# A change to a kernel

A Trainium2 kernel in raw Bass. Each change is traced through the code before it is run; then its result is given, and at the end why.

## The inputs

From the reference program:

~~~python
kernel_name = 'mk_decoder_preln_d2_seqx_r8_70d41b'
~~~

The reference program's inputs, by name, type and shape:

~~~text
x: float32 [64, 128, 128]
ctx_1024: float32 [64, 77, 128]
mask_BxS2_ik0: int32 [64, 77]
L0_attn_w_qkv: float32 [384, 128]
L0_attn_b_qkv: float32 [384]
L0_attn_w_out: float32 [128, 128]
L0_attn_b_out: float32 [128]
L0_xattn_ln_g: float32 [128]
L0_xattn_ln_b: float32 [128]
L0_xattn_Wq: float32 [128, 1024]
L0_xattn_Wkv: float32 [128, 2048]
L0_xattn_Wm: float32 [128, 1024]
L0_xattn_Wo: float32 [1024, 128]
L0_xattn_bo: float32 [128]
L0_ffn_router_w: float32 [8, 128]
L0_ffn_w1: float32 [8, 128, 512]
L0_ffn_b1: float32 [8, 512]
L0_ffn_w2: float32 [8, 512, 128]
L0_ffn_b2: float32 [8, 128]
L1_attn_W1: float32 [128, 512]
L1_attn_b1: float32 [512]
L1_attn_W2: float32 [128, 128]
L1_attn_b2: float32 [128]
L1_attn_gamma: float32 [128]
L1_attn_beta: float32 [128]
L1_xattn_Wq: float32 [128, 128]
L1_xattn_bq: float32 [128]
L1_xattn_Wk: float32 [128, 128]
L1_xattn_bk: float32 [128]
L1_xattn_Wv: float32 [128, 128]
L1_xattn_bv: float32 [128]
L1_xattn_Wo: float32 [128, 128]
L1_xattn_bo: float32 [128]
L1_ffn_w_gate: float32 [352, 128]
L1_ffn_w_up: float32 [352, 128]
L1_ffn_w_down: float32 [128, 352]
~~~

## The kernel

This version passes the check below. Parts that the changes do not touch are left out, as marked.

~~~python
from contextlib import ExitStack
import numpy as np
import concourse.bass as bass
from concourse import mybir
F32 = mybir.dt.float32
BF16 = mybir.dt.bfloat16
I32 = mybir.dt.int32
U32 = mybir.dt.uint32
ALU = mybir.AluOpType
ACT = mybir.ActivationFunctionType
AX = mybir.AxisListType
B, S, D = 64, 128, 128
# ... lines 13 to 18 left out
E, FF = 8, 512
CAP = -(-3 * B * S // (2 * E))
# ... lines 21 to 25 left out
def due(value):
    return not isinstance(value, int) or value > 0
def inside(b):
    return not isinstance(b, int) or 0 <= b < B
# ... lines 30 to 45 left out
def over_sequences(eng, step, n=B, head=2, tail=2):
    for b in range(head):
        step(b, b % 2, False)
    with eng.Fori(head // 2, (n - tail) // 2) as j:
# ... lines 50 to 53 left out
def over_sequences_and_ends(eng, step, before, after, head=2, tail=6):
    for b in range(-before, head):
        step(b, b % 2)
    with eng.Fori(head // 2, (B - tail) // 2) as j:
# ... lines 58 to 61 left out
def over_fours(eng, step, n, head, tail):
    for b in range(head):
        step(b, b % 4)
    with eng.Fori(head // 4, (n - tail) // 4) as j:
# ... lines 66 to 119 left out
def stage_causal_attention(nc, X, w, consts, tiles, later, rest, rest_loaded):
    with ExitStack() as ctx:
# ... lines 122 to 152 left out
        with nc.Block() as block:
# ... lines 154 to 192 left out
                def transposes(b, g):
                    pe.wait_ge(pn_made, 4 * b + g + 1)
                    if g == 0 and due(b):
                        pe.wait_ge(prT_act, 3 * b)
                    if g == 1 and due(b):
                        pe.wait_ge(prT_dve, b)
                    if g > 1:
                        pe.wait_ge(prT_act, 3 * b + g - 1)
                    for u in range(NU):
                        last = pe.transpose(tr[:, g % 2, 128 * u:128 * u + 128], pn[:, g, u], consts.ident[:])
                    last.then_inc(tr_made, 1)
# ... lines 204 to 247 left out
            def _(dve):
# ... lines 249 to 304 left out
                def step(b, p, last):
# ... lines 306 to 328 left out
                    if isinstance(b, int) and b == 1:
# ... lines 330 to 356 left out
            def _(act):
                def copy_xT(b):
                    if due(b):
                        act.wait_ge(proj_made, b)
                    if due(b):
                        act.wait_ge(v_made, b)
                    act.wait_ge(xT_made, b + 1)
                    act.activation(xT[:], p_xT, ACT.Copy).then_inc(xT_copied, 1)
# ... lines 365 to 379 left out
                def step(b, p, last):
# ... lines 381 to 383 left out
                    if inside(b + 2):
                        copy_xT(b + 2)
                    copy_probs(b, p, 1)
                    copy_probs(b, p, 2)
                copy_xT(0)
                copy_xT(1)
# ... lines 390 to 428 left out
def memory_attention_weights(mem, w):
# ... lines 430 to 436 left out
    rwT = mem.sbuf("rwT", [128, E])
    tri = mem.sbuf("tri", [128, 128])
    rank = mem.sbuf("rank", [128, E])
    base = mem.sbuf("base", [128, E])
# ... lines 441 to 449 left out
def stage_memory_attention(nc, X, w, consts, tiles):
    KN = S + CK
    NJ = 4
    with ExitStack() as ctx:
# ... lines 454 to 464 left out
        minus = mem.sbuf("minus", [128, 2, E])
        least = mem.sbuf("least", [128, 2])
        hit = mem.sbuf("hit", [128, 2, E])
# ... lines 468 to 471 left out
        one_hot = mem.sbuf("one_hot", [128, 2, E], BF16)
        both = mem.sbuf("both", [128, E])
        earlier = mem.sbuf("earlier", [128, E], BF16)
        place = mem.sbuf("place", [128, 2, E])
        chosen_base = mem.sbuf("chosen_base", [128, 2, E])
# ... lines 477 to 535 left out
        with nc.Block() as block:
            @block.sync
            def _(sp):
# ... lines 539 to 546 left out
                with sp.Fori(1, B // 2) as j:
                    load(j)
            @block.tensor
            def _(pe):
# ... lines 551 to 554 left out
                def router_logits(n, dst):
                    if due(n):
                        pe.wait_ge(pj_copied, n)
                    for i in range(2):
                        last = pe.matmul(dst[:, E * i:E * i + E], rT[:, i], rwT[:], start=True, stop=True)
                    return last
                def count(s, dst):
# ... lines 562 to 565 left out
                    pe.matmul(dst[:, 0:2 * E], ones_bf[:], earlier[:].unsqueeze(1).broadcast_to([128, 2, E]), start=True,
                              stop=False)
                    pe.matmul(dst[:, E:2 * E], ones_bf[:], one_hot[:, 0], start=False, stop=False)
                    return pe.matmul(dst[:, 0:2 * E], tri_bf[:], one_hot[:].rearrange("p i e -> p (i e)"), start=False,
                                     stop=True)
                def project(b, p, k):
# ... lines 572 to 588 left out
                    elif kind == "mk":
# ... lines 590 to 592 left out
                    elif kind == "v":
                        last = pe.matmul(dst, xT[:], wv[:, c], start=True, stop=True)
                    elif kind == "rT":
                        last = transpose_choice(b - 3 + c, c, dst)
                    elif kind == "lg":
                        last = router_logits(n, dst)
                    elif kind == "place":
                        last = count(b - 5, dst)
                    elif kind == "mv":
# ... lines 602 to 621 left out
                def transposes(b, j, i):
                    m = 2 * (NJ * b + j) + i
                    pe.wait_ge(normed, m + 1)
                    if due(m):
                        pe.wait_ge(prT_made, m)
                    for h in range(2):
                        for t in range(2):
                            o = 256 * h + 128 * t
                            last = pe.transpose(tr[:, o:o + 128], pn[:, j % 2, 2 * i + h, 128 * t:128 * t + 128],
                                                consts.ident[:])
                    last.then_inc(tr_made, 1)
# ... lines 633 to 654 left out
                def step(b, p, _):
                    first, last = isinstance(b, int) and b == 0, isinstance(b, int) and b == B - 1
                    for j in range(NJ):
# ... lines 658 to 661 left out
                        elif j == 1:
# ... lines 663 to 665 left out
                        elif not first:
# ... lines 667 to 669 left out
                        elif not last:
# ... lines 671 to 680 left out
                def after(i):
# ... lines 682 to 686 left out
                    elif i in (1, 5):
# ... lines 688 to 700 left out
            def _(dve):
# ... lines 702 to 750 left out
                def choose_best(s):
                    n = 4 * s
                    per_token = lambda t: t[:].unsqueeze(2).broadcast_to([128, 2, E])
                    per_expert = lambda t: t[:].unsqueeze(1).broadcast_to([128, 2, E])
# ... lines 755 to 763 left out
                def choose(s):
                    n = 4 * s
                    per_token = lambda t: t[:].unsqueeze(2).broadcast_to([128, 2, E])
                    per_expert = lambda t: t[:].unsqueeze(1).broadcast_to([128, 2, E])
# ... lines 768 to 800 left out
                def between_copies(b, p, j):
                    last = isinstance(b, int) and b == B - 1
                    ahead = not isinstance(b, int) or b + 2 < B
                    from_step = lambda n: not isinstance(b, int) or b >= n
# ... lines 805 to 832 left out
                def step(b, p, _):
                    last = isinstance(b, int) and b == B - 1
                    ahead = not isinstance(b, int) or b + 2 < B
                    for j in range(NJ):
# ... lines 837 to 853 left out
                        elif not last:
# ... lines 855 to 901 left out
            def _(act):
                def copy_route(kind, c, src, b):
                    if kind == "rT":
                        return act.activation(rT[:, c], src[:, 0:128], ACT.Copy, scale=-1.0)
                    src = src[:, 0:2 * E].rearrange("p (i e) -> p i e", i=2)
# ... lines 907 to 923 left out
                def copy_projection(b, p, k):
# ... lines 925 to 940 left out
                    elif kind == "q":
                        op = act.activation(q[:, p, 4 * c:4 * c + 4], src.rearrange("p (i q) -> p i q", i=4), ACT.Copy,
                                            scale=-XD ** -0.5)
                    elif kind == "k":
                        op = act.activation(kT[:, p, 4 * c:4 * c + 4, 0:S], src.rearrange("p (i q) -> p i q", i=4),
                                            ACT.Copy)
                    elif kind == "mk":
                        op = act.activation(ck[:, 2 * c:2 * c + 2].rearrange("p i r k -> p (i r k)"),
                                            src[:, 0:4 * CK], ACT.Copy)
                    elif kind in ("rT", "lg", "place"):
                        op = copy_route(kind, c, src, b)
                    elif kind == "v":
# ... lines 953 to 973 left out
                def step(b, p, _):
                    last = isinstance(b, int) and b == B - 1
                    routed = not isinstance(b, int) or b >= 3
                    for j in range(NJ):
# ... lines 978 to 984 left out
                        elif j == 1:
# ... lines 986 to 990 left out
                        elif not (isinstance(b, int) and b == 0):
# ... lines 992 to 1010 left out
            def _(pool):
# ... lines 1012 to 1030 left out
                def add_bias(b):
                    pool.wait_ge(ln.xn_done, b + 1)
                    pool.tensor_tensor(X[:, b], X[:, b], bo[:], ALU.add).then_inc(bo_added, 1)
                def route_norm(b, p):
                    pool.wait_ge(r_moments, b + 1)
                    pool.tensor_tensor(r_var[:, p:p + 1], r_mv[:, p, 1:2], consts.eps[:, 0:1], ALU.add)\
                        .then_inc(r_eps_added, 1)
                    pool.wait_ge(r_eps_added, b + 1)
                    if due(b - 1):
                        pool.wait_ge(XN_done, b - 1)
                    pool.tensor_tensor(r_rstd[:, p:p + 1], r_var[:, p:p + 1], consts.minus_half[:, 0:1], ALU.pow)\
                        .then_inc(r_rstd_done, 1)
                def scatter(src, h):
                    for i in range(2):
                        n = 2 * h + i
                        pool.indirect_dma_start(out=buf, out_offset=bass.IndirectOffsetOnAxis(ap=put[:, n:n + 1], axis=0),
                                                in_=src[:, i], in_offset=None, bounds_check=E * CAP - 1,
                                                oob_is_err=False).then_inc(scattered, 16)
                def keep(s):
                    pool.wait_ge(XN_done, s + 2)
                    if due(s):
                        pool.wait_ge(scattered, 16 * s)
                    for i in range(2):
                        pool.tensor_tensor(kept_XN[:, i], XN[:, i], ones[:], ALU.mult).then_inc(XN_kept, 1)
                def step(b, p, _):
                    from_step = lambda n: p == 0 and (not isinstance(b, int) or b >= n)
                    if from_step(6):
                        pool.wait_ge(placing, 3 * b - 12)
                        pool.wait_ge(XN_kept, b - 4)
                    add_bias(b)
                    if from_step(6):
                        scatter(kept_XN, 0)
                    if not isinstance(b, int) or b + 2 < B:
                        both_norms(b + 2, p)
                    if from_step(4):
                        keep(b - 4)
                    if isinstance(b, int) and b == B - 1:
                        pool.wait_ge(placing, 3 * B - 12)
                        pool.wait_ge(XN_kept, B - 4)
                        scatter(kept_XN, 0)
                    if inside(b - 1):
                        route_norm(b - 1, 1 - p)
                both_norms(0, 0)
                both_norms(1, 1)
                pool.wait_ge(buf_zeroed, 16 * rows.shape[0])
                over_sequences(pool, step, **steps)
                pool.wait_ge(placing, 3 * B - 6)
                scatter(XN[:, 0:2], 1)
                route_norm(B - 1, 1)
                pool.wait_ge(placing, 3 * B)
                scatter(XN[:, 2:4], 2)
                pool.wait_ge(scattered, 16 * B)
def no_weights(mem, w):
    return (), []
def stage_experts(nc, X, w, consts, tiles):
    T = 4
    G = CAP // (128 * T)
    buf, answers = w["scratch_x"], w["scratch_y"]
    NF = FF // 128
    with ExitStack() as ctx:
        mem = Memory(nc, ctx, "e")
        w1 = mem.sbuf("w1", [128, 2, FF])
        w2 = mem.sbuf("w2", [128, 2, NF, 128])
        b1 = mem.sbuf("b1", [128, 2, NF])
        b2 = mem.sbuf("b2", [128, 2, 128])
        xr = mem.sbuf("xr", [128, 2, T, 128])
        xT = mem.sbuf("xT", [128, 2, 512])
        hT = mem.sbuf("hT", [128, 2, NF, 512])
        yr = mem.sbuf("yr", [128, 2, T, 128])
        px = mem.psum("px", [128, 2, 512])
        ph = mem.psum("ph", [128, 4, 512])
        py = mem.psum("py", [128, 2, 512])
        w_loaded = [mem.sem("w_loaded0"), mem.sem("w_loaded1")]
        x_loaded = [mem.sem("x_loaded0"), mem.sem("x_loaded1")]
        xT_made, xT_copied = mem.sem("xT_made"), mem.sem("xT_copied")
        h_made, h_done = mem.sem("h_made"), mem.sem("h_done")
        y_made, y_done = mem.sem("y_made"), mem.sem("y_done")
        stored = [mem.sem("stored0"), mem.sem("stored1")]
        N = 2 * G
        tiles = lambda t: t.rearrange("(g t p) d -> g p t d", t=T, p=128)
# ... lines 1111 to 1118 stand in the diff
                def body(j):
                    for r in range(2):
                        e = 2 * j + r
                        if due(N * (j - 1) + G * (r + 1)):
                            sp.wait_ge(y_made, N * (j - 1) + G * (r + 1))
                        if due(N * (j - 1) + G * (r + 1)):
                            sp.wait_ge(y_done, N * (j - 1) + G * (r + 1))
                        sp.dma_start(w1[:, r], w["e_w1"][e]).then_inc(w_loaded[r], 16)
                        sp.dma_start(w2[:, r], w["e_w2"][e].rearrange("(f p) d -> p f d", p=128))\
                            .then_inc(w_loaded[r], 16)
                        sp.dma_start(b1[:, r], w["e_b1"][e]).then_inc(w_loaded[r], 16)
                        sp.dma_start(b2[:, r], w["e_b2"][e].unsqueeze(0).broadcast_to([128, D])).then_inc(w_loaded[r], 16)
                        for g in range(G):
                            k = G * r + g
                            n = N * j + k
# ... lines 1134 to 1140 stand in the diff
                    sp.dma_start(y_rows[n], yr[:, ring]).then_inc(stored[ring], 16)
                over_pairs(sp, body)
                store(N * E // 2 - 2, 0)
                store(N * E // 2 - 1, 1)
                for s in stored:
                    sp.wait_ge(s, 16 * (E // 2) * G)
            @block.tensor
            def _(pe):
                def transposes(j, k):
                    n = N * j + k
                    if due(16 * (G * j + k // 2 + 1)):
                        pe.wait_ge(x_loaded[k % 2], 16 * (G * j + k // 2 + 1))
                    if due(n - 1):
                        pe.wait_ge(xT_copied, n - 1)
                    for t in range(T):
                        last = pe.transpose(px[:, k % 2, 128 * t:128 * t + 128], xr[:, k % 2, t], consts.ident[:])
                    last.then_inc(xT_made, 1)
                def up(j, k):
                    n = N * j + k
                    r = k // G
                    if k % G == 0:
                        if due(64 * (j + 1)):
                            pe.wait_ge(w_loaded[r], 64 * (j + 1))
                    pe.wait_ge(xT_copied, n + 1)
                    for f in range(NF):
                        if due(NF * (n - 1) + f + 1):
                            pe.wait_ge(h_done, NF * (n - 1) + f + 1)
                        pe.matmul(ph[:, f], w1[:, r, 128 * f:128 * f + 128], xT[:, k % 2], start=True, stop=True)\
                            .then_inc(h_made, 1)
                def down(j, k):
                    n = N * j + k
                    r = (k // G) % 2
                    if due(n - 1):
                        pe.wait_ge(y_done, n - 1)
                    pe.wait_ge(h_done, NF * n + NF)
                    for t in range(T):
                        for f in range(NF):
                            last = pe.matmul(py[:, k % 2, 128 * t:128 * t + 128], hT[:, k % 2, f, 128 * t:128 * t + 128],
                                             w2[:, r, f], start=f == 0, stop=f == NF - 1)
# ... lines 1180 to 1191 stand in the diff
            def _(act):
                def body(j):
                    for k in range(N):
                        n = N * j + k
                        r = k // G
                        if due(n - 1):
                            act.wait_ge(y_made, n - 1)
                        if k % G == 0:
                            if due(64 * (j + 1)):
                                act.wait_ge(w_loaded[r], 64 * (j + 1))
                        for f in range(NF):
                            act.wait_ge(h_made, NF * n + f + 1)
                            act.activation(hT[:, k % 2, f], ph[:, f], ACT.Gelu, bias=b1[:, r, f:f + 1])\
                                .then_inc(h_done, 1)
                over_pairs(act, body)
            @block.vector
            def _(dve):
                def copy_xT(j, k):
                    if due(NF * (N * j + k - 1)):
                        dve.wait_ge(h_made, NF * (N * j + k - 1))
                    dve.wait_ge(xT_made, N * j + k + 1)
                    dve.tensor_copy(xT[:, k % 2], px[:, k % 2]).then_inc(xT_copied, 1)
                def add_bias(j, k):
                    n = N * j + k
                    if due(16 * (G * j + k // 2)):
                        dve.wait_ge(stored[k % 2], 16 * (G * j + k // 2))
                    dve.wait_ge(y_made, n + 1)
                    dve.tensor_tensor(yr[:, k % 2], py[:, k % 2].rearrange("p (t d) -> p t d", t=T),
                                      b2[:, k // G].unsqueeze(1).broadcast_to([128, T, 128]), ALU.add)\
# ... lines 1221 to 1231 stand in the diff
    w1 = mem.sbuf("w1", [128, 4, 128])
    w2 = mem.sbuf("w2", [128, 128])
    b2 = mem.sbuf("b2", [128, 128])
    gain = mem.sbuf("gain", [128, 2])
    rows = mem.sbuf("rows", [128, 256])
    ones = mem.sbuf("ones", [128, 640])
    part = mem.sbuf("part", [128, 3])
    own = mem.sbuf("own", [128, NU])
    loads = [(w1[:].rearrange("p a b -> p (a b)"), w["d_w1"]), (w2[:], w["d_w2"]), (b2[:], bcast(w["d_b2"])),
            (gain[:], w["d_gain"]), (rows[:], w["d_rows"]), (ones[:], w["d_ones"]), (part[:], w["d_part"]),
            (own[:], w["d_own"])]
    return (w1, w2, b2, gain, rows, ones, part, own), loads
def stage_silu_attention(nc, X, w, consts, tiles):
    answers = w["scratch_y"]
    AHEAD = 5
    LEAD = 4
    with ExitStack() as ctx:
        mem = Memory(nc, ctx, "d")
        w1, w2, b2, gain, rows, ones, part, own = tiles
        parts = mem.sbuf("parts", [128, 3, 256], BF16)
        rest = mem.sbuf("rest", [128, 256])
        biases = mem.sbuf("biases", [128, 640], BF16)
        mean_of = mem.sbuf("mean_of", [128, 128])
        w2g = mem.sbuf("w2g", [128, 128])
        beta = mem.sbuf("beta", [128, 128])
        w2c = mem.sbuf("w2c", [128, 128])
        const = mem.sbuf("const", [128, 128])
        xT = mem.sbuf("xT", [128, 2, 128])
        qku = mem.sbuf("qku", [128, 4, 3, 128])
        vx = mem.sbuf("vx", [128, 4, NU, 128])
        qx = mem.sbuf("qx", [128, 2, NU, 128])
        at = mem.sbuf("at", [128, 2, NG, NU, 128])
        zT = mem.sbuf("zT", [128, 128])
        xn = mem.sbuf("xn", [128, 2, 128])
        x_stats = mem.sbuf("x_stats", [128, 2, 6])
        z_stats = mem.sbuf("z_stats", [128, 2, 6])
        mv = mem.sbuf("mean_var", [128, 2, 2, 2])
        var_eps = mem.sbuf("var_eps", [128, 2, 2])
        rstd = mem.sbuf("rstd", [128, 2, 2])
        early = mem.sbuf("early", [128, AHEAD, D])
        got = mem.sbuf("got", [128, 4, D])
        index = mem.sbuf("index", [128, 4], U32)
        sc = mem.psum("sc", [128, NG, 512])
        pq = mem.psum("pq", [128, 512])
        po = mem.psum("po", [128, 512])
        px = mem.psum("px", [128, 512])
        pz = mem.psum("pz", [128, 512])
        p_v, p_qku, p_z, p_y = pq[:, 0:128], pq[:, 128:512], pz[:, 0:128], pz[:, 128:256]
        prepared, folded = mem.sem("prepared"), mem.sem("folded")
        gain_spread, zeroed = mem.sem("gain_spread"), mem.sem("zeroed")
        early_fetched = [mem.sem(f"early_fetched{n}") for n in range(AHEAD)]
        fetched = [mem.sem(f"fetched{n}") for n in range(4)]
        index_made, combined = mem.sem("index_made"), mem.sem("combined")
        x_seen, z_seen, moments_done = mem.sem("x_seen"), mem.sem("z_seen"), mem.sem("moments_done")
        eps_added, rstd_done, xn_done = mem.sem("eps_added"), mem.sem("rstd_done"), mem.sem("xn_done")
        xT_made, xT_copied, proj_made = mem.sem("xT_made"), mem.sem("xT_copied"), mem.sem("proj_made")
        qk_acted, vx_made, qx_made = mem.sem("qk_acted"), mem.sem("vx_made"), mem.sem("qx_made")
        scored, at_made, pv_made = mem.sem("scored"), mem.sem("at_made"), mem.sem("pv_made")
        zT_made, y_made = mem.sem("zT_made"), mem.sem("y_made")
        const_added, y_added = mem.sem("const_added"), mem.sem("y_added")
        steps = dict(n=B + 2, head=4, tail=10)
        with nc.Block() as block:
            @block.tensor
            def _(pe):
                def transpose_x(b, p):
                    pe.wait_ge(xn_done, b + 1)
                    if due(b):
                        pe.wait_ge(xT_copied, b)
                    pe.transpose(px[:, 0:128], xn[:, p], consts.ident[:]).then_inc(xT_made, 1)
                def project(b, p):
                    if due(b):
                        pe.wait_ge(vx_made, b)
                    pe.matmul(pq[:], biases[:, 0:128], biases[:, 128:640], start=True, stop=False)
                    pe.wait_ge(xT_copied, b + 1)
                    pe.matmul(p_v, xT[:, p], w1[:, 1], start=False, stop=False)
                    for n, k in enumerate((2, 3, 0)):
                        last = pe.matmul(pq[:, 128 * n + 128:128 * n + 256], w1[:, k], xT[:, p], start=False, stop=n == 2)
                    last.then_inc(proj_made, 1)
                def score(b, r):
                    if due(b):
# ... lines 1312 to 1356 left out
            def _(act):
                def copy_xT(b, p):
                    if due(b - 1):
                        act.wait_ge(proj_made, b - 1)
                    act.wait_ge(xT_made, b + 1)
                    act.activation(xT[:, p], px[:, 0:128], ACT.Copy).then_inc(xT_copied, 1)
# ... lines 1363 to 1382 left out
                def step(b, r):
# ... lines 1384 to 1386 left out
                    if inside(b + 2):
                        copy_xT(b + 2, r % 2)
# ... lines 1389 to 1394 left out
                copy_xT(0, 0)
                activate(0, 0)
                spread_values(0, 0)
                copy_xT(1, 1)
# ... lines 1399 to 1506 left out
            def _(pool):
# ... lines 1508 to 1510 left out
                def fetch(b, dst, offset, sem):
                    pool.indirect_dma_start(out=dst, out_offset=None, in_=answers,
                                            in_offset=bass.IndirectOffsetOnAxis(ap=offset, axis=0),
                                            bounds_check=E * CAP - 1, oob_is_err=False).then_inc(sem, 16)
# ... lines 1515 to 1552 left out
def stage_context_attention(nc, X, w, consts, tiles):
    KP = 96
    with ExitStack() as ctx:
# ... lines 1556 to 1591 left out
        with nc.Block() as block:
# ... lines 1593 to 1633 left out
                def transposes(b, g):
                    copied = prT_dve if g % 2 else prT_act
                    pe.wait_ge(pn_made, 4 * b + g + 1)
                    if due(2 * b + g // 2):
                        pe.wait_ge(copied, 2 * b + g // 2)
                    for u in range(NU):
                        last = pe.transpose(tr[0:KP, g % 2, 128 * u:128 * u + 128], pn[:, g, u], consts.ident[:])
                    last.then_inc(tr_made, 1)
# ... lines 1642 to 1783 left out
            def _(act):
                def copy_xT(b):
                    if due(b):
                        act.wait_ge(proj_made, b)
                    act.wait_ge(xT_made, b + 1)
                    act.activation(xT[:], p_xT, ACT.Copy).then_inc(xT_copied, 1)
# ... lines 1790 to 1804 left out
                def step(b, p):
                    if inside(b - 1):
                        copy_even(b - 1, 1 - p, 0)
                    if inside(b + 1):
                        copy_xT(b + 1)
# ... lines 1810 to 1916 left out
def fp4_round(eng, f, b, p, q_read):
    if due(b):
        eng.wait_ge(f.q_done, b)
    eng.wait_ge(f.sum_done, b + 1)
    eng.tensor_tensor(f.rounded[:], f.sum[:, p], f.magic[:, p], ALU.subtract).then_inc(f.round_done, 1)
    if due(b - 1):
        eng.wait_ge(q_read, b - 1)
    eng.wait_ge(f.round_done, b + 1)
    eng.tensor_tensor(blocks(f.q[:, p]), blocks(f.rounded[:]), per_block(f.scale[:, p]), ALU.mult)\
# ... lines 1926 to 1932 left out
def stage_fp4_ffn(nc, X, w, consts, tiles):
    with ExitStack() as ctx:
# ... lines 1935 to 1947 left out
        py = mem.psum("py", [128, 512])
# ... lines 1949 to 1964 left out
        with nc.Block() as block:
# ... lines 1966 to 2014 left out
            def _(act):
# ... lines 2016 to 2021 left out
                def copy_xT(b):
                    if due(b):
                        act.wait_ge(gu_made, b)
                    act.wait_ge(xT_made, b + 1)
                    act.activation(xT[:], pm, ACT.Copy).then_inc(xT_copied, 1)
# ... lines 2027 to 2038 left out
                def step(b, p, last):
                    if inside(b + 1):
                        copy_xT(b + 1)
# ... lines 2042 to 2051 left out
                copy_xT(0)
# ... lines 2053 to 2180 left out
def build(nc, w):
    with ExitStack() as ctx:
        mem = Memory(nc, ctx, "all")
        w = w | {n: nc.dram_tensor(n, (E * CAP, D), F32, kind="Internal").ap() for n in ("scratch_x", "scratch_y")}
# ... lines 2185 to 2222 left out
def laid_out(i):
# ... lines 2224 to 2250 left out
    a["rank"] = np.arange(E, 0, -1, dtype=np.float32)
    a["base"] = (np.arange(E) * CAP - 1).astype(np.float32)
    a["e_w1"], a["e_w2"] = f(i["L0_ffn_w1"]), f(i["L0_ffn_w2"])
    a["e_b1"] = f(f(i["L0_ffn_b1"]).reshape(E, FF // 128, 128).transpose(0, 2, 1))
# ... lines 2255 to 2287 left out
~~~

## The check

Each version is built for the chip and then run in the instruction-level simulator with its race detector on. The run must end, and the outputs must be finite and agree with the reference within bounds. A version can fail by a data race, a semaphore race, a deadlock, NaN or inf, wrong values, a read of memory that it has not written, or a refusal by the build. The simulator fills memory that was never written with NaN and refuses most reads of bytes that still belong to an earlier tile.

## Change 1, to the kernel above

~~~diff
--- before.py
+++ after.py
@@ -1111,8 +1111,9 @@
         x_rows, y_rows = tiles(buf), tiles(answers)
         def over_pairs(eng, body):
             body(0)
-            with eng.Fori(1, E // 2) as j:
+            with eng.Fori(1, E // 2 - 1) as j:
                 body(j)
+            body(E // 2 - 1)
         with nc.Block() as block:
             @block.sync
             def _(sp):
@@ -1134,7 +1135,7 @@
                             if due(n - 1):
                                 sp.wait_ge(xT_made, n - 1)
                             sp.dma_start(xr[:, k % 2], x_rows[n]).then_inc(x_loaded[k % 2], 16)
-                            if not (isinstance(j, int) and k < 2):
+                            if not (isinstance(j, int) and j == 0 and k < 2):
                                 store(n - 2, k % 2)
                 def store(n, ring):
                     sp.wait_ge(y_done, n + 1)
@@ -1180,12 +1181,16 @@
                     last.then_inc(y_made, 1)
                 def body(j):
                     for k in range(N):
-                        transposes(j, k)
                         up(j, k)
+                        if k < N - 1:
+                            transposes(j, k + 1)
+                        elif not (isinstance(j, int) and j == E // 2 - 1):
+                            transposes(j + 1, 0)
                         if k > 0:
                             down(j, k - 1)
                         elif not (isinstance(j, int) and j == 0):
                             down(j - 1, N - 1)
+                transposes(0, 0)
                 over_pairs(pe, body)
                 down(E // 2 - 1, N - 1)
             @block.scalar
@@ -1221,11 +1226,15 @@
                         .then_inc(y_done, 1)
                 def body(j):
                     for k in range(N):
-                        copy_xT(j, k)
+                        if k < N - 1:
+                            copy_xT(j, k + 1)
+                        elif not (isinstance(j, int) and j == E // 2 - 1):
+                            copy_xT(j + 1, 0)
                         if k > 0:
                             add_bias(j, k - 1)
                         elif not (isinstance(j, int) and j == 0):
                             add_bias(j - 1, N - 1)
+                copy_xT(0, 0)
                 over_pairs(dve, body)
                 add_bias(E // 2 - 1, N - 1)
 def silu_attention_weights(mem, w):
~~~

### Trace

Step 1. The diff, hunk by hunk.
- `over_pairs`: the loop becomes `Fori(1, 3)` and a python `body(3)` follows. All four engines of the expert stage use it.
- SP: the store guard gains `j == 0`. It touches `yr`, `stored`, `y_done`.
- PE: `transposes(0, 0)` moves in front. Each trip runs `up(n)`, `transposes(n+1)`, `down(n-1)`. It touches `px`, `xr`, `ph`, `xT`, `xT_made`, `x_loaded`, `xT_copied`.
- DVE: `copy_xT(0, 0)` moves in front. Each trip runs `copy_xT(n+1)`, `add_bias(n-1)`. It touches `xT`, `px`, `xT_copied`, `h_made`.

Step 2. Constants. CAP = ceil(3·64·128/16) = 1536, G = 3, N = 6, NF = 4, E//2 = 4, so tiles n run 0..23. N is even, so k%2 equals n%2, and the ring also agrees across pair boundaries: k=5 is ring 1, the next k=0 is ring 0.

Step 3. Trip counts. `body(0)`, Fori j = 1, 2, `body(3)` cover j = 0..3 once each. In PE, `transposes` gets n=0 before the loop, n+1 for every k<5, and 6(j+1) at k=5 unless j is the integer 3. That makes tiles 0..23 once each. DVE has the same pattern for `copy_xT`. `down` and `add_bias` skip only when j is the integer 0 and k=0, and the trailing calls supply tile 23, so both also run 24 times.

Step 4. Does the integer `body(3)` lose stores? The old guard `isinstance(j, int) and k < 2` would skip stores 16 and 17 there. The new guard `isinstance(j, int) and j == 0 and k < 2` skips only n = 0 and 1. Stores 0..21 come from the loop, and 22 and 23 from the two trailing calls. Each ring has 12 stores, 192 increments, which equals the final `sp.wait_ge(s, 16 * (E // 2) * G)`.

Step 5. Expressions with `j + 1`. In the Fori, `transposes(j + 1, 0)` forms N*(j+1), n-1 and 16*(G*(j+1)+1). `copy_xT(j + 1, 0)` forms NF*(N*(j+1)-1). The kernel already computes `64 * (j + 1)` and, through `down(j - 1, N - 1)`, `NF * n + NF` with n = N*(j-1)+5, which is the same depth. The tile index is not used for a register slice in either function; slots use k only. From `body(0)`, `transposes(1, 0)` waits x_loaded[0] ≥ 16·(3+0+1) = 64: three ring-0 loads in j=0 plus the first of j=1. That matches.

Step 6. `px` reuse. `transposes(n+1)` writes px[(n+1)%2], last read by `copy_xT(n-1)`. Its wait is `pe.wait_ge(xT_copied, n)` in terms of the current trip, so copies 0..n-1 are complete. Numbers: tile 2 waits for 1, covering copy 0 of slot 0; tile 18 waits for 17, covering copy 16; tile 23 waits for 22, covering copy 21. Tiles 0 and 1 have no predecessor. Each px slot is 512 fp32, a whole 2 KiB bank, so the copy of the other slot does not share a bank.

Step 7. `xT` reuse. Could `copy_xT(n+1)`, now issued a trip earlier, overwrite operands of `up(n-1)`? Its wait is `h_made` ≥ 4·n, meaning all four matmuls of tiles 0..n-1 have finished. For tile 2 the value is 4, exactly `up(0)`; for tile 6 it is 20, tiles 0..4; for tile 23 it is 88, tiles 0..21. `up(n)` reads the other slot. The read side is `pe.wait_ge(xT_copied, n + 1)`, so data is present.

Step 8. `xr` and its semaphores. Load n waits xT_made ≥ n-1, so `transposes(n-2)`, the last reader of that slot, is finished. That transpose had waited for its own x_loaded value, so two loads of one ring are never in flight together, and the wait can only be met by its own increments. The Trainium skill's DMA page warns about two DMAs in flight sharing a semaphore; this chain avoids that.

Step 9. Can the lookahead deadlock? The new need is that PE trip n, before `down(n-1)`, requires load n+1. SP issues load n+1 after `store(n-2)`, which needs y_done ≥ n-1, that is `add_bias(n-2)`. DVE runs that in trip n-1 after `copy_xT(n)`, and it needs `down(n-2)`, in PE trip n-1. Both precede. `copy_xT(n)` needs `transposes(n)`, also in PE trip n-1 and ahead of `down(n-2)`. No edge points forward. Start: `transposes(0)`, `copy_xT(0)`, `up(0)`, `transposes(1)`, `copy_xT(1)`, `up(1)`, then `transposes(2)` needs load 2. Load 2 waits xT_made ≥ 1 and is issued before `store(0)`. `down(0)` follows it. `transposes(3)` needs load 3, behind `store(0)`, y_done ≥ 1, from `down(0)` and `add_bias(0)` in trip 1. Progress holds.

Step 10. Weight waits standing ahead of a load. For j, r=0, SP waits y_made and y_done ≥ 6j-3 before load 6j. `transposes(6j)` is in trip 6j-1, when downs through 6j-3 have been issued (count 6j-2). For r=1 the value is 6j before load 6j+3; at trip 6j+2 downs through 6j give 6j+1. Both are reachable. For j=3: 15 against 16, and 18 against 19. `add_bias` counts match, since `add_bias(n-2)` precedes `copy_xT(n+1)` on DVE.

Step 11. Weight reuse and `w_loaded`. No weight read moved ahead of its wait: `up` still waits 64(j+1) at k = 0 and 3, and ACT does too. Reloading ring r needs y_made and y_done past the last tile that used it, which covers `w1`, `w2`, `b1` and `b2`. `b2` in `add_bias` is reached through y_made after a PE that waited for w_loaded.

Step 12. `ph`, `hT`, `py`, `yr`. `up(n)` on bank f waits h_done ≥ 4(n-1)+f+1. ACT tile n waits y_made ≥ n-1, supplied by `down(n-2)` in PE trip n-1, before `up(n)`. `down(n-1)` waits y_done ≥ n-2 and h_done ≥ 4n. `add_bias(m)` waits for all earlier stores of its ring: for m=23 that is 16·(9+2) = 176, eleven stores, the last being `store(21)`, which SP issues after load 23 without needing `add_bias(23)`. The transpose between `up` and `down` writes its own bank, so no accumulation group in py is disturbed.

Step 13. Weighing. Every slot reuse has a wait that covers it and the counts agree at both ends. The riskiest new access is the early `copy_xT(n+1)` into `xT`, closed by `dve.wait_ge(h_made, NF * (N * j + k - 1))`. The next riskiest is the early transpose, closed by its `xT_copied` wait. A pass is forecast.

Verdict before the run: it passes the check (chance of passing: 96 in 100).

### Result

The version passed the check. It also gave the right result on a Trainium2 chip.

## Why change 1 passed

A near version deadlocked:

~~~text
DeadlockException: Deadlock detected!
simulate(): machine quiescent with 5 timeline(s) still parked — deadlock:
  Core 0: SP waits for DVE, DVE waits for SP.
  The program has branches, so an instruction said to be still to come may never run.
  Core 0: SP is stuck at I-7151 (DMACopy, kernel.py:1142): e_y_done (Sem118) is 18 and must be >= 19. DVE I-8292 (TensorTensor, kernel.py:1224) would add 1, but comes 1 instruction after I-8291, where DVE is stuck; 5 more instructions would add to it.
[cut]
~~~

From that version to this one:

~~~diff
--- before.py
+++ after.py
@@ -1136,5 +1136,5 @@
                                 sp.wait_ge(xT_made, n - 1)
                             sp.dma_start(xr[:, k % 2], x_rows[n]).then_inc(x_loaded[k % 2], 16)
-                            if not (isinstance(j, int) and k < 2):
+                            if not (isinstance(j, int) and j == 0 and k < 2):
                                 store(n - 2, k % 2)
                 def store(n, ring):
~~~

The place where this change could most easily have broken is the last pair. `over_pairs` now calls `body(E // 2 - 1)` with a Python integer, so any test of `isinstance(j, int)` that meant "first pair" also fires at j = 3. The guard `isinstance(j, int) and j == 0 and k < 2` keeps stores 16 and 17, and every ring still gets 12 stores.

The near version lacks `j == 0`. At j = 3 it skips `store(16, 0)` and `store(17, 1)`. Ring 0 then holds 8 stores (tiles 0 to 14), so `stored[0]` stays at 128. `add_bias` for tile 18 waits `16 * (G * j + k // 2)` = 144. The message fits: `e_y_done` is 18, from tiles 0 to 17. SP needs 19, which is `store(18, 0)` waiting for `y_done`, n + 1. The TensorTensor that would raise it stands one instruction behind the DVE's stuck one. The message does not print that wait's value; 144 follows from the code.

The lookahead holds as well. `copy_xT` for tile n+1 waits `h_made` ≥ 4n, so `up(n-1)` has finished with the slot. `transposes` for tile n+1 waits `xT_copied` ≥ n, so copy n-1 has read the bank. The deciding rule comes from the code: each wait's count must be reached by increments that can be issued while it still waits.

The trace in hindsight. Step 4 decided it: it named stores 16 and 17 as what the old guard would drop at `body(3)`, and recounted 12 stores per ring, 192 increments. Step 12 gave the matching `add_bias` rule, though neither step followed the old guard to tile 18's wait for 144. The recount confirms 4n in step 7, 15 against 16 and 18 against 19 in step 10, and 176 in step 12. The fp32 size of a `px` slot in step 6 rests on left-out lines, the default dtype of `mem.psum`. The result settles, for the simulator, the deadlock question of steps 9 and 10 and the `j + 1` expressions of step 5; the chip's right result is separate evidence.

To carry over. When the last trip of a device loop is peeled into a Python call, check every `isinstance(j, int)` guard that stood for the first trip, and count the stores or increments it now skips against the later waits on them.
